# A change to a kernel

A Trainium2 kernel in raw Bass. Each change is traced through the code before it is run; then its result is given, and at the end why.

## The inputs

From the reference program:

~~~python
kernel_name = 'mk_macaron_d1_jaxref_r8_a9ba8a'
_drawn_inputs = setup_inputs
def setup_inputs(seed: int=0):
    np.random.seed(seed)
    _w = jnp.asarray
    def _L0_attn_setup():
        import jax, jax.numpy as jnp
        import numpy as np
        NUM_HEADS = 16
        key = jax.random.key(seed)
        x = jax.random.normal(key, (4, 256, 128), dtype=jnp.float32)
        return {'x': x}
    _L0_attn_in = _L0_attn_setup()
    def _L0_ffn_setup():
        import jax, jax.numpy as jnp
        import numpy as np
        D_MODEL = 128
        NUM_EXPERTS = 8
        TOP_K = 2
        B, S = (4, 256)
        key = jax.random.key(seed)
        ks = jax.random.split(key, 7)
        scale_in = 1.0 / np.sqrt(D_MODEL)
        scale_hid = 1.0 / np.sqrt(2 * D_MODEL)
        return {'x': jax.random.normal(ks[0], (B, S, D_MODEL), dtype=jnp.float32), 'Wg': jax.random.normal(ks[1], (D_MODEL, NUM_EXPERTS), dtype=jnp.float32) * scale_in, 'bg': jnp.zeros((NUM_EXPERTS,), dtype=jnp.float32), 'W1': jax.random.normal(ks[2], (NUM_EXPERTS, D_MODEL, 2 * D_MODEL), dtype=jnp.float32) * scale_in, 'b1': jnp.zeros((NUM_EXPERTS, 2 * D_MODEL), dtype=jnp.float32), 'W2': jax.random.normal(ks[3], (NUM_EXPERTS, 2 * D_MODEL, D_MODEL), dtype=jnp.float32) * scale_hid, 'b2': jnp.zeros((NUM_EXPERTS, D_MODEL), dtype=jnp.float32)}
    _L0_ffn_in = _L0_ffn_setup()
    _d = {'L0_attn_x': _L0_attn_in['x'], 'L0_ffn_Wg': _L0_ffn_in['Wg'], 'L0_ffn_bg': _L0_ffn_in['bg'], 'L0_ffn_W1': _L0_ffn_in['W1'], 'L0_ffn_b1': _L0_ffn_in['b1'], 'L0_ffn_W2': _L0_ffn_in['W2'], 'L0_ffn_b2': _L0_ffn_in['b2']}
    _x0 = _d['L0_attn_x']
    _d['L0_attn_x'] = jax.random.normal(jax.random.fold_in(jax.random.key(seed), 1), (16, 512, 128), dtype=_x0.dtype)
    del _x0
    return _d
def setup_inputs(seed=0):
    import zlib
    import numpy as np
    out = dict(_drawn_inputs(seed))
    spreads = {'L0_ffn_bg': (0.0, 0.1), 'L0_ffn_b1': (0.0, 0.1), 'L0_ffn_b2': (0.0, 0.1)}
    factors = {}
    for name, (base, spread) in spreads.items():
        noise = np.random.default_rng([zlib.crc32(name.encode()), seed]).standard_normal(out[name].shape)
        drawn = base * np.exp(spread * noise) if base else spread * noise
        out[name] = jnp.asarray(drawn.astype(out[name].dtype))
    for name, factor in factors.items():
        out[name] = (out[name] * factor).astype(out[name].dtype)
    return out
~~~

## The kernel

This version passes the check below. Parts that the changes do not touch are left out, as marked.

~~~python
from contextlib import ExitStack
import concourse.bass as bass
import numpy as np
from concourse import mybir
P = 128
S, T, D = 16, 512, 128
J = T // P
E, F = 8, 256
C = F // P
TOPK = 2
PARTS = 4
AHEAD = 2
H, HD = 16, 8
# ... lines 14 to 50 stand in the diff
    return c
# ... lines 52 to 59 stand in the diff
    with eng.Fori(1, n - 1) as i:
        body(i)
    body(n - 1)
def build(nc, x_in, wg_in, bg_in, w1_in, b1_in, w2_in, b2_in, const_in, gates_dram, out):
    with ExitStack() as ctx:
        def sb(name, shape, dt=F32):
            return ctx.enter_context(nc.sbuf_tensor(name, shape, dt))
        def sem(name):
            return ctx.enter_context(nc.semaphore(name))
        X = sb("X", [P, S * J * D])
# ... lines 70 to 75 left out
        b1 = sb("b1", [P, E * C])
        b2 = sb("b2", [PARTS * E, D])
        b2_high = sb("b2_high", [PARTS * E, D], F32R)
# ... lines 79 to 85 stand in the diff
        stats = sb("stats", [P, 2, J, 6])
        halves = sb("halves", [P, J, 2])
        apart = sb("apart", [P, J])
# ... lines 89 to 95 left out
        xnf = sb("xnf", [P, 2, J, D])
        xnT = sb("xnT", [P, T])
        xh, xl = sb("xh", [P, 2, T], F32R), sb("xl", [P, 2, T], F32R)
        logit_rows = sb("logit_rows", [P, P])
        lg = sb("lg", [P, J, E])
        before = sb("before", [P, J, E, E])
# ... lines 102 to 112 left out
        gateT = sb("gateT", [PARTS * E, 2, T], F32R)
        gate_rows = sb("gate_rows", [E, 2, T])
        hid = sb("hid", [P, 2, C, T])
# ... lines 116 to 152 stand in the diff
        xs_out = out.rearrange("s (p j) d -> p s (j d)", j=J)
        def tokens(s, j=0, n=J):
            return X[:, bass.ds((s * J + j) * D, n * D)]
        @block.sync
        def _(sp):
# ... lines 158 to 176 left out
            for p in range(2):
                def body(i):
                    for u in range(2):
                        s = i * 2 + u
                        if p == 1 and not (isinstance(i, int) and s == 0):
                            store(s - 1)
                        if not (isinstance(i, int) and s == S - 1):
                            if p == 0 and isinstance(i, int) and s == 0:
# ... lines 185 to 194 stand in the diff
        def norm_stats(dve, a, s, n, u):
            for j in range(J):
                nc.vector.bn_stats(stats[:, u, j, :], tokens(s, j, 1)).then_inc(sm[a + "stats"], 1)
        def norm_rows(dve, a, s, n, u, into, free):
# ... lines 199 to 202 left out
            for j in range(J):
                to, rows = into(tokens(s, j, 1), u, j)
# ... lines 205 to 227 left out
        def norm_powers(pool, a, n, u):
            pool.wait_ge(sm[a + "vare"], n + 1)
            nc.gpsimd.tensor_tensor(rstd[:, u, :], vare[:, :], each(MINUS_HALF), ALU.pow).then_inc(sm[a + "rstd"], 1)
        def norm_pool(pool, a, n, u):
            norm_means(pool, a, n, u)
# ... lines 233 to 254 stand in the diff
            ins.then_inc(sm["f_logits"], 1)
        def ffn_turn_logits(pe, n):
            pe.wait_ge(sm["f_logit_rows"], n + 1)
            nc.tensor.transpose(ps[:, routing_bank(n), P:2 * P], logit_rows[:, :], ident).then_inc(sm["f_logits_turned"], 1)
        def ffn_turn_gates(pe, n):
            pe.wait_ge(sm["f_parts"], n + 1)
            for j in range(J):
                ins = nc.tensor.transpose(ps[0:PARTS * E, routing_bank(n), j * P:(j + 1) * P],
                                          gate_parts[:, j, :, :].rearrange("p k e -> p (k e)"), ident)
            ins.then_inc(sm["f_gturned"], 1)
# ... lines 265 to 269 left out
        def ffn_tensor(pe, p):
            def hidden(n, u, e, c):
# ... lines 272 to 274 left out
                at = slice(c * P, (c + 1) * P)
                o = ps[:, C * (e % 2) + c, :]
                reached(pe, sm["f_relu"], (n * E + e - 2) * C + c + 1)
                nc.tensor.matmul(o, W1h[:, e, at], xh[:, u, :], start=True, stop=False)
                nc.tensor.matmul(o, W1h[:, e, at], xl[:, u, :], start=False, stop=False)
# ... lines 280 to 286 stand in the diff
            def expert(n, u, e):
                m, o = n * E + e, ps[:, OUTPUT[u], :]
                for c in range(C):
                    pe.wait_ge(sm["f_high"], m * C + c + 1)
                    nc.tensor.matmul(o, W2h[:, e, c, :], gh[:, e % 2, c, :], start=False, stop=False)
                    nc.tensor.matmul(o, W2l[:, e, c, :], gh[:, e % 2, c, :], start=False, stop=False)
                for c, low in ((1, "f_low_dve"), (0, "f_low_pool")):
                    pe.wait_ge(sm[low], m + 1)
                    ins = nc.tensor.matmul(o, W2h[:, e, c, :], gl[:, e % 2, c, :], start=False,
                                           stop=(e == E - 1 and c == 0))
                ins.then_inc(sm["f_expert"], 1)
            def body(i):
                for u in range(2):
# ... lines 300 to 303 left out
                    for e in range(E):
# ... lines 305 to 318 left out
                        if e == 5 and later:
                            ffn_logits(pe, n + 2)
                        if e == 6 and later:
# ... lines 322 to 332 stand in the diff
                nc.tensor.transpose(ps[:, TURN, 0:E * C], b1r[:, :], ident[0:E * C, 0:E * C]).then_inc(sm["b1_turned"], 1)
                ffn_logits(pe, 0)
# ... lines 335 to 363 left out
        def halve_b2(dve):
            rows = slice(0, PARTS * E)
# ... lines 366 to 369 left out
            nc.vector.tensor_scalar(b2_low[:, :], b2_low[:, :], K[rows, B2_LOW:B2_LOW + 1], None, ALU.mult).then_inc(sm["b2_scaled"], 1)
            dve.wait_ge(sm["b2_scaled"], 1)
            nc.vector.scalar_tensor_tensor(b2p[:, :], b2_high[:, :].bitcast(F32), K[rows, B2_HIGH:B2_HIGH + 1], b2_low[:, :],
                                           ALU.mult, ALU.add).then_inc(sm["b2_set"], 1)
# ... lines 374 to 380 stand in the diff
                                    bg[:, :].unsqueeze(1).to_broadcast([P, J, E]), ALU.add).then_inc(sm["f_lg"], 1)
            dve.wait_ge(sm["f_lg"], n + 1)
# ... lines 383 to 406 left out
        def ffn_halve_gates(dve, n):
            dve.wait_ge(sm["f_gate"], n + 1)
            nc.vector.tensor_copy(gate_parts[:, :, 1:PARTS:2, :].bitcast(F32R),
                                  gate_parts[:, :, 0:1, :].to_broadcast([P, J, 2, E])).then_inc(sm["f_gate_high"], 1)
            dve.wait_ge(sm["f_gate_high"], n + 1)
            nc.vector.tensor_tensor(gate_parts[:, :, 2, :], gate_parts[:, :, 0, :], gate_parts[:, :, 1, :],
                                    ALU.subtract).then_inc(sm["f_parts"], 1)
        def ffn_norm_rows(dve, s, n, u):
            norm_rows(dve, "f_", s, n, u, lambda rows, u, j: (xnf[:, u, j, :], rows), [("f_turned", n - 1)])
        def ffn_vector(dve, p):
# ... lines 417 to 437 left out
            def body(i):
                for u in range(2):
# ... lines 440 to 444 left out
                    for e in range(E):
# ... lines 446 to 470 left out
                        if p == 0 and last:
                            if e == 1:
# ... lines 473 to 483 stand in the diff
                first_half_of_w1(dve)
                second_half_of_w1(dve)
                ffn_low_rows(dve, 0, 0)
                dve.wait_ge(sm["small_in"], 16 * 7)
                ffn_ranking(dve, 0)
                ffn_gating(dve, 0)
                ffn_halve_gates(dve, 0)
                halve_b2(dve)
# ... lines 492 to 498 stand in the diff
            low(p * S, 0)
            pairs_of_sequences(dve, body)
            add(S - 1, p * S + S - 1, 1)
# ... lines 502 to 511 stand in the diff
            nc.scalar.activation(logit_rows[:, :], ps[:, routing_bank(n), 0:P], ACT.Copy).then_inc(sm["f_logit_rows"], 1)
        def ffn_weights(act, n):
            act.wait_ge(sm["f_below"], n + 1)
            reached(act, sm["f_picked"], n)
            nc.scalar.activation(weight[:, :, :], below[:, :, :], ACT.Exp).then_inc(sm["f_weight"], 1)
        def ffn_copy_gates(act, n, u):
            act.wait_ge(sm["f_gturned"], n + 1)
            reached(act, sm["f_expert"], (n - 1) * E)
            nc.scalar.activation(gateT[:, u, :], ps[0:PARTS * E, routing_bank(n), :], ACT.Copy).then_inc(sm["f_gateT"], 1)
            reached(act, sm["f_gates_stored"], 16 * (n - 1))
            nc.scalar.activation(gate_rows[:, u, :], ps[0:E, routing_bank(n), :], ACT.Copy).then_inc(sm["f_gate_rows"], 1)
        def ffn_scalar(act, p):
# ... lines 524 to 566 left out
            if p == 0:
                ffn_copy_rows(act, 0, 0)
                ffn_copy_high(act, 0, 0)
                act.wait_ge(sm["b1_turned"], 1)
                nc.scalar.activation(b1[:, :], ps[:, TURN, 0:E * C], ACT.Copy).then_inc(sm["b1_set"], 1)
# ... lines 572 to 579 stand in the diff
            ffn_copy_rows(act, p * S + 1, 1)
            ffn_copy_high(act, p * S + 1, 1)
# ... lines 582 to 585 left out
        def ffn_ties(pool, n):
# ... lines 587 to 594 left out
        def ffn_gpsimd(pool, p):
# ... lines 596 to 601 left out
            def body(i):
                for u in range(2):
# ... lines 604 to 606 left out
                    for e in range(E):
# ... lines 608 to 615 left out
                        if later and e == 2:
                            norm_powers(pool, "f_", n + 2, u)
                        if later and e == 7:
# ... lines 619 to 625 stand in the diff
                ffn_ties(pool, 0)
                second_half_of_w2(pool)
                norm_pool(pool, "f_", 1, 1)
# ... lines 629 to 841 stand in the diff
            ffn_gpsimd(pool, 1)
# ... lines 843 to 853 stand in the diff
        def _(act):
            act.dma_start(K[:, :], const_in).then_inc(sm["const_in"], 16)
            act.dma_start(W1[:, :, :], w1_in.rearrange("e d f -> d e f")).then_inc(sm["w1_in"], 16)
            act.dma_start(W2[:, :, :, :], w2_in.rearrange("e (c p) d -> p e c d", c=C)).then_inc(sm["w2_in"], 16)
            ffn_scalar(act, 0)
            attn_scalar(act)
            ffn_scalar(act, 1)
# ... lines 861 to 867 stand in the diff
            ffn_vector(dve, 1)
def kernel(**inputs):
# ... lines 870 to 880 left out
~~~

## The check

Each version is built for the chip and then run in the instruction-level simulator with its race detector on. The run must end, and the outputs must be finite and agree with the reference within bounds. A version can fail by a data race, a semaphore race, a deadlock, NaN or inf, wrong values, a read of memory that it has not written, or a refusal by the build. The simulator fills memory that was never written with NaN and refuses most reads of bytes that still belong to an earlier tile. The race detector takes semaphore waits and drains, with what follows from them, as order. Queue order serves between TensorE's matmuls and transposes, except in the row-tile case below; on another engine it does not order a compute instruction's write after an earlier compute instruction's read, whatever the distance. It also counts as data races, when nothing orders them, two engines on one PSUM bank and 32-partition quadrant, reads included; two matmuls from different row tiles of one tiling mode into one bank and quadrant; and two Pool instructions in which different Q7 cores both read or both write the same 16 partitions, the cores being counted from each operand's start partition. A wait on an engine's compute instruction covers its earlier compute instructions. Most reads of SBUF or PSUM bytes last written under another tensor's name are refused, padding included.

## Change 1, to the kernel above

~~~diff
--- before.py
+++ after.py
@@ -14,37 +14,28 @@
 Q = 4
 G = H // Q
 W = P // Q
-STAGES = J * 2
-REP = W // HD
+UNITS = J * 2
+RING = 8
+SIDES = 2
 EPS = 1e-5
 CENTRED = float(T)
 SCORE = 1.0 / CENTRED ** 2
-UNIT_ROWS = 4096.0
+UNIT = 4096.0
 SHIFT = 50.0
 F32, F16, BF16 = mybir.dt.float32, mybir.dt.float16, mybir.dt.bfloat16
 F32R = mybir.dt.float32r
 ALU = mybir.AluOpType
 ACT = mybir.ActivationFunctionType
 AX = mybir.AxisListType
-IDENT, BLOCK, TRI = 0, P, 2 * P
-KEY_LO, QUERY_LO, SHIFT_ROW, KEEP_EVEN, UNIT_EVEN, KEEP_ODD, UNIT_ODD, MINUS_HALF, MINUS_SHIFT, B2_HIGH, B2_LOW, HALF, APART, PER_COLUMN, EPSILON = range(
-    TRI + E * E, TRI + E * E + 15)
-NCONST = TRI + E * E + 15
+IDENT, TRI = 0, P
+MINUS_HALF, B2_HIGH, B2_LOW, HALF, APART, PER_COLUMN, EPSILON = range(TRI + E * E, TRI + E * E + 7)
+NCONST = TRI + E * E + 7
 def constants():
     c = np.zeros((P, NCONST), np.float32)
     row = np.arange(P)
-    quadrant, copy = row // W, row % W // HD
     c[:, IDENT:IDENT + P] = np.eye(P)
-    c[:, BLOCK:BLOCK + P] = (quadrant[:, None] == quadrant[None, :]) & (copy == 0)[:, None]
     c[:, TRI:TRI + E * E] = (np.arange(E)[None, :] < np.arange(E)[:, None]).reshape(-1)
-    c[:, KEY_LO] = -1.0 * (copy == 1)
-    c[:, QUERY_LO] = -1.0 * (copy >= 2)
-    c[:, SHIFT_ROW] = -1.0 / (UNIT_ROWS * HD) * (copy == 3)
-    for odd, keep, unit in ((0, KEEP_EVEN, UNIT_EVEN), (1, KEEP_ODD, UNIT_ODD)):
-        c[:, keep] = (quadrant % 2 == odd) & (copy < 3)
-        c[:, unit] = UNIT_ROWS * ((quadrant % 2 == odd) & (copy == 3))
     c[:, MINUS_HALF] = -0.5
-    c[:, MINUS_SHIFT] = -SHIFT
     c[:, HALF], c[:, APART], c[:, PER_COLUMN], c[:, EPSILON] = 0.5, D / 4.0, 1.0 / D, EPS
     c[:, B2_HIGH] = (E <= row) & (row < 3 * E)
     c[:, B2_LOW] = (3 * E <= row) & (row < 4 * E)
@@ -52,8 +43,6 @@
 def reached(eng, sem, value):
     if not isinstance(value, int) or value > 0:
         eng.wait_ge(sem, value)
-def groups_after(g):
-    return S * G - 1 - g if isinstance(g, int) else S * G
 def pairs_of_sequences(eng, body):
     n = S // 2
     body(0)
@@ -79,7 +68,8 @@
         b2_low = sb("b2_low", [PARTS * E, D])
         b2p = sb("b2p", [PARTS * E, D], F32R)
         K = sb("K", [P, NCONST])
-        block_bf = sb("block_bf", [P, P], BF16)
+        ident16 = sb("ident16", [P, P], F16)
+        ones = sb("ones", [P, P])
         ident = K[:, IDENT:IDENT + P]
         def const(n):
             return K[:, n:n + 1]
@@ -116,37 +106,36 @@
         gated = sb("gated", [P, 2, C, T])
         gh, gl = sb("gh", [P, 2, C, T], F32R), sb("gl", [P, 2, C, T], F32R)
         yT = sb("yT", [P, T])
-        xna = sb("xna", [P, 2, J, H, REP, HD])
-        value = sb("value", [P, 2, J, H, W])
-        negsum = sb("negsum", [P, 1])
-        cent = sb("cent", [P, T])
-        high = sb("high", [P, T], F16)
-        square = sb("square", [P, T], BF16)
-        keys = sb("keys", [P, T], F16)
-        part = sb("part", [P, T], F16)
-        key_even = sb("key_even", [P, 2, T], F16)
-        key_odd = sb("key_odd", [P, 2, T], F16)
-        query = sb("query", [P, 2, T], F16)
-        probs = sb("probs", [P, STAGES // 2, 2, T])
-        ring = [probs[:, k, :, :] for k in range(STAGES // 2)] + [rows[:, k, :, :] for rows in (hid, gated) for k in range(2)]
-        mixed = sb("mixed", [P, 2, T])
-        gates_on_all = [probs[:, :, :, :].rearrange("p r o t -> p (r o t)").rearrange("p (e t) -> p e t", e=E),
-                        xna[:, :, :, :, :, :].rearrange("p u j h r i -> p (u j h r i)").rearrange("p (e t) -> p e t", e=E)]
-        W2 = xna[:, 0, :, :, :, :].rearrange("p j h r i -> p (j h r i)").rearrange("p (e c d) -> p e c d", e=E, c=C)
-        recip = sb("recip", [P, J, Q])
-        normed = sb("normed", [P, J, Q, HD])
+        xna = sb("xna", [P, 2, J, D])
+        cent = sb("cent", [P, J, D])
+        square = sb("square", [P, J * H, HD])
+        norms = sb("norms", [P, J * H])
+        kq = sb("kq", [P, 2, 2, T], F16)
+        value = sb("value", [P, 2, SIDES, J, G // SIDES, Q, W])
+        probs = sb("probs", [P, RING // 2, 2, T])
+        wide = sb("wide", [P, E * T])
+        rows16 = wide[:, :].bitcast(F16).rearrange("p (u k h w) -> p u k h w", u=2, k=2, w=W)
+        ring = [probs[:, k, :, :] for k in range(RING // 2)] + [rows[:, k, :, :] for rows in (hid, gated) for k in range(2)]
+        mixed = sb("mixed", [P, T])
+        gates_on_all = [wide[:, :].rearrange("p (e t) -> p e t", e=E),
+                        probs[:, :, :, :].rearrange("p r o t -> p (r o t)").rearrange("p (e t) -> p e t", e=E)]
+        W2 = probs[:, 0:2, :, :].rearrange("p r o t -> p (r o t)").rearrange("p (e c d) -> p e c d", e=E, c=C)
+        recip = sb("recip", [P, SIDES, J * Q])
+        normed = sb("normed", [P, SIDES, J * Q, HD])
         ps = ctx.enter_context(nc.psum_tensor("ps", [P, 8, T], F32))
         OUTPUT = (4, 5)
         PREP, TURN = 6, 7
-        names = """const_in w1_in w2_in small_in x_first x_rest stored value_set block_set wg_cleared b1_turned b1_set
+        MIX, MISC = 6, 7
+        misc16 = ps[:, MISC, :].bitcast(F16)
+        names = """const_in w1_in w2_in small_in x_first x_rest stored value_set ident_set wg_cleared b1_turned b1_set
             w1_high w1_low w2_high w2_low b2_high_set b2_low_set b2_scaled b2_set
             f_halves f_apart f_mean f_spread f_between f_squares f_var f_vare f_rstd f_xn f_turned f_xnT f_xh f_xl f_logits f_logit_rows f_logits_turned f_lg f_before
             f_equal f_tied f_ranks f_rank f_top f_below f_weight f_picked f_total f_inv f_gate f_gate_high
             f_parts f_gturned f_gateT f_gate_rows f_gates_stored f_gates_ahead f_gates_rest
             f_stats f_hidden f_relu f_gated f_high f_low_dve f_low_pool f_expert
             f_output f_back f_added
-            a_stats a_halves a_apart a_mean a_spread a_between a_squares a_var a_vare a_rstd a_xn a_value a_turned a_sum a_cent a_high a_square a_norms a_keys a_part
-            a_keyed a_query a_scores a_probs a_mixed a_copied a_back a_recip a_normed a_added""".split()
+            a_stats a_halves a_apart a_mean a_spread a_between a_squares a_var a_vare a_rstd a_xn a_value a_means a_cent a_square a_cleared a_high a_low a_norms a_rows
+            a_turned a_operands a_scores a_probs a_mixed a_copied a_back a_recip a_normed a_added""".split()
         sm = {n: sem(n) for n in names}
         block = ctx.enter_context(nc.Block())
         xs_in = x_in.rearrange("s (p j) d -> p s (j d)", j=J)
@@ -185,10 +174,10 @@
                                 sp.wait_ge(sm["w2_low"], 1)
                             spread_gates(p * S + s + 1, 1 - u)
                 if p == 1:
-                    sp.wait_ge(sm["a_mixed"], S * G * STAGES)
                     sp.wait_ge(sm["a_turned"], S * G)
-                    sp.wait_ge(sm["a_value"], S)
                 spread_gates(p * S, 0)
+                if p == 1:
+                    sp.wait_ge(sm["a_mixed"], S * G * J)
                 pairs_of_sequences(sp, body)
             store(S - 1)
             sp.wait_ge(sm["stored"], 16 * S)
@@ -233,22 +222,26 @@
             norm_variances(pool, a, n)
             norm_powers(pool, a, n, u)
         def routing_bank(n):
-            return OUTPUT[0] if isinstance(n, int) and n % S == 0 else TURN
+            return OUTPUT[0] if isinstance(n, int) and n == 0 else TURN
+        def rows_bank(n):
+            return MISC if isinstance(n, int) and n == S else PREP
         def ffn_turn(pe, n, u):
             pe.wait_ge(sm["f_xn"], n + 1)
             reached(pe, sm["f_xl"], n)
             if isinstance(n, int) and n == S:
-                pe.wait_ge(sm["a_query"], S * G)
+                pe.wait_ge(sm["a_operands"], S * G - 1)
+            if isinstance(n, int) and n == S + 1:
+                pe.wait_ge(sm["a_copied"], S * G // SIDES)
             for j in range(J):
-                ins = nc.tensor.transpose(ps[:, PREP, j * P:(j + 1) * P], xnf[:, u, j, :], ident)
+                ins = nc.tensor.transpose(ps[:, rows_bank(n), j * P:(j + 1) * P], xnf[:, u, j, :], ident)
             ins.then_inc(sm["f_turned"], 1)
         def ffn_logits(pe, n):
             pe.wait_ge(sm["f_xnT"], n + 1)
             reached(pe, sm["f_gate_rows"], n)
             if isinstance(n, int) and n == S:
-                pe.wait_ge(sm["a_copied"], S * G - 1)
+                pe.wait_ge(sm["a_normed"], S * G // SIDES - 1)
             if isinstance(n, int) and n == S + 1:
-                pe.wait_ge(sm["a_normed"], S * G)
+                pe.wait_ge(sm["a_normed"], S * G // SIDES)
             for j in range(J):
                 ins = nc.tensor.matmul(ps[j * W:(j + 1) * W, routing_bank(n), 0:P], WG[:, :], xnT[:, j * P:(j + 1) * P],
                                        start=True, stop=True)
@@ -280,7 +273,7 @@
                 nc.tensor.matmul(o, W1l[:, e, at], xh[:, u, :], start=False, stop=True).then_inc(sm["f_hidden"], 1)
             def biases(n, u):
                 pe.wait_ge(sm["f_gateT"], n + 1)
-                if isinstance(n, int) and n % S == 0:
+                if isinstance(n, int) and n == 0:
                     pe.wait_ge(sm["f_gate_rows"], n + 1)
                 reached(pe, sm["f_added"], n - 1)
                 nc.tensor.matmul(ps[:, OUTPUT[u], :], b2p[:, :], gateT[:, u, :], start=True, stop=False)
@@ -322,11 +315,11 @@
                             ffn_turn_logits(pe, n + 2)
                         if p == 0 and last:
                             if e == 4:
-                                attn_turn(pe, 0, 0, 0, 0)
-                            if e == 6:
-                                attn_norms(pe, 0)
+                                pe.wait_ge(sm["f_gate_rows"], S)
+                                attn_means(pe, 0)
                             if e == 7:
-                                attn_turn(pe, 1, 0, 0, 1)
+                                pe.wait_ge(sm["a_cent"], 1)
+                                attn_turn(pe, 0)
             if p == 0:
                 ffn_turn(pe, 0, 0)
                 pe.wait_ge(sm["small_in"], 16 * 7)
@@ -374,7 +367,7 @@
         def ffn_low_rows(dve, n, u):
             dve.wait_ge(sm["f_xh"], n + 1)
             reached(dve, sm["f_hidden"], (n - 1) * E * C)
-            nc.vector.tensor_tensor(xl[:, u, :], ps[:, PREP, :], xh[:, u, :].bitcast(F32), ALU.subtract).then_inc(sm["f_xl"], 1)
+            nc.vector.tensor_tensor(xl[:, u, :], ps[:, rows_bank(n), :], xh[:, u, :].bitcast(F32), ALU.subtract).then_inc(sm["f_xl"], 1)
         def ffn_ranking(dve, n):
             dve.wait_ge(sm["f_logits_turned"], n + 1)
             nc.vector.tensor_tensor(lg[:, :, :], ps[:, routing_bank(n), P:2 * P].rearrange("p (j w) -> p j w", w=W)[:, :, 0:E],
@@ -473,11 +466,15 @@
                                 dve.wait_ge(sm["f_added"], 1)
                                 norm_stats(dve, "a_", 0, 0, 0)
                             if e == 3:
-                                attn_norm_rows(dve, 0, 0)
+                                attn_norm_rows(dve, 0)
+                            if e == 4:
+                                attn_centre(dve, 0)
                             if e == 5:
-                                attn_centre(dve, 0)
+                                attn_halves(dve, 0)
                             if e == 6:
-                                attn_operands(dve, 0, 0)
+                                attn_shift(dve, 0)
+                            if e == 7:
+                                attn_operands(dve, 0)
             if p == 0:
                 norm_stats(dve, "f_", 0, 0, 0)
                 ffn_norm_rows(dve, 0, 0, 0)
@@ -492,7 +489,7 @@
                 norm_stats(dve, "f_", 1, 1, 1)
                 ffn_norm_rows(dve, 1, 1, 1)
             else:
-                dve.wait_ge(sm["a_added"], S * G)
+                dve.wait_ge(sm["a_added"], S * G // SIDES)
             ffn_low_rows(dve, p * S + 1, 1)
             ffn_ranking(dve, p * S + 1)
             gate_hidden(p * S, 0, 0)
@@ -502,10 +499,10 @@
         def ffn_copy_rows(act, n, u):
             act.wait_ge(sm["f_turned"], n + 1)
             reached(act, sm["f_logits"], n)
-            nc.scalar.activation(xnT[:, :], ps[:, PREP, :], ACT.Copy).then_inc(sm["f_xnT"], 1)
+            nc.scalar.activation(xnT[:, :], ps[:, rows_bank(n), :], ACT.Copy).then_inc(sm["f_xnT"], 1)
         def ffn_copy_high(act, n, u):
             reached(act, sm["f_hidden"], (n - 1) * E * C)
-            nc.scalar.activation(xh[:, u, :], ps[:, PREP, :], ACT.Copy).then_inc(sm["f_xh"], 1)
+            nc.scalar.activation(xh[:, u, :], ps[:, rows_bank(n), :], ACT.Copy).then_inc(sm["f_xh"], 1)
         def ffn_copy_logits(act, n):
             act.wait_ge(sm["f_logits"], n + 1)
             reached(act, sm["f_logits_turned"], n)
@@ -572,8 +569,8 @@
                 ffn_copy_logits(act, 0)
                 first_half_of_w2(act)
                 ffn_weights(act, 0)
-            ffn_copy_gates(act, p * S, 0)
             if p == 0:
+                ffn_copy_gates(act, 0, 0)
                 act.wait_ge(sm["b1_set"], 1)
             relu(p * S, 0)
             relu(p * S, 1)
@@ -619,7 +616,9 @@
                             ffn_ties(pool, n + 2)
                         if p == 0 and last and e == 1:
                             norm_pool(pool, "a_", 0, 0)
-                        if p == 0 and last and e == 5:
+                        if p == 0 and last and e == 2:
+                            attn_clear_rows(pool)
+                        if p == 0 and last and e == 4:
                             attn_square_rows(pool, 0)
             if p == 0:
                 norm_pool(pool, "f_", 0, 0)
@@ -629,213 +628,242 @@
             ffn_ties(pool, p * S + 1)
             low(p * S, 0)
             pairs_of_sequences(pool, body)
-        def attn_turn(pe, g, s, u, hg):
+        def attn_means(pe, s):
+            pe.wait_ge(sm["a_xn"], s + 1)
+            for j in range(J):
+                ins = nc.tensor.matmul(ps[:, MISC, 0:D], ones[:, :], xna[:, s % 2, j, :], start=(j == 0), stop=(j == J - 1))
+            ins.then_inc(sm["a_means"], 1)
+        def attn_turn(pe, g):
+            s, hg = g // G, g % G
             if hg == 0:
-                pe.wait_ge(sm["a_xn"], s + 1)
-            reached(pe, sm["a_query"], g)
-            for j in range(J):
-                rows = xna[:, u, j, hg * Q:(hg + 1) * Q, :, :].rearrange("p q r i -> p (q r i)")
-                ins = nc.tensor.transpose(ps[:, PREP, j * P:(j + 1) * P], rows, ident)
+                pe.wait_ge(sm["a_rows"], s + 1)
+            for k in range(2):
+                for j in range(J):
+                    rows = rows16[:, s % 2, k, j * H + hg * Q:j * H + (hg + 1) * Q, :].rearrange("p h w -> p (h w)")
+                    ins = nc.tensor.transpose(misc16[:, k * T + j * P:k * T + (j + 1) * P], rows, ident16[:, :])
             ins.then_inc(sm["a_turned"], 1)
-        def attn_norms(pe, g):
-            pe.wait_ge(sm["a_square"], g + 1)
-            nc.tensor.matmul(ps[:, PREP, :], block_bf[:, :], square[:, :], start=True, stop=True).then_inc(sm["a_norms"], 1)
         def attn_tensor(pe):
-            def scores(g, b, kk):
-                j, half = kk // 2, kk % 2
-                if kk == 0:
-                    pe.wait_ge(sm["a_query"], g + 1)
-                reached(pe, sm["a_probs"], g * STAGES + kk - 1)
-                at = slice(half * 2 * W, (half + 1) * 2 * W)
-                for odd, keyed in enumerate((key_even, key_odd)):
-                    ins = nc.tensor.matmul(ps[:, 2 * (kk % 2) + odd, :], keyed[at, b, j * P:(j + 1) * P], query[at, b, :],
+            def scores(n):
+                g, j, half = n // UNITS, n % UNITS // 2, n % 2
+                if n % UNITS == 0:
+                    pe.wait_ge(sm["a_operands"], g + 1)
+                reached(pe, sm["a_probs"], n - 2)
+                for odd in range(2):
+                    q = 2 * half + odd
+                    at = slice(q * W, (q + 1) * W)
+                    ins = nc.tensor.matmul(ps[:, 2 * (n % 3) + odd, :], kq[at, g % 2, 0, j * P:(j + 1) * P], kq[at, g % 2, 1, :],
                                            start=True, stop=True)
                 ins.then_inc(sm["a_scores"], 1)
-            def mix(g, s, u, b, hg, kk):
-                j, half = kk // 2, kk % 2
-                if kk == 0:
+            def mix(g, j):
+                s, hg = g // G, g % G
+                side, m = hg % SIDES, hg // SIDES
+                if hg == 0 and j == 0:
                     pe.wait_ge(sm["a_value"], s + 1)
-                    reached(pe, sm["a_copied"], g - 1)
-                pe.wait_ge(sm["a_probs"], g * STAGES + kk + 1)
-                for odd in range(2):
-                    q = 2 * half + odd
-                    ins = nc.tensor.matmul(ps[q * W:(q + 1) * W, 4 + b, :], value[:, u, j, hg * Q + q, :],
-                                           ring[kk][:, odd, :], start=(j == 0), stop=(j == J - 1))
+                if side == 0 and j == 0:
+                    reached(pe, sm["a_copied"], g // SIDES)
+                pe.wait_ge(sm["a_probs"], g * UNITS + 2 * j + 2)
+                for q in range(Q):
+                    ins = nc.tensor.matmul(ps[q * W:(q + 1) * W, MIX, :], value[:, s % 2, side, j, m, q, :],
+                                           ring[(g * UNITS + 2 * j + q // 2) % RING][:, q % 2, :],
+                                           start=(side == 0 and j == 0), stop=(side == SIDES - 1 and j == J - 1))
                 ins.then_inc(sm["a_mixed"], 1)
-            def back(g, b):
-                pe.wait_ge(sm["a_copied"], g + 1)
-                reached(pe, sm["a_normed"], g)
+            def back(m):
+                pe.wait_ge(sm["a_copied"], m + 1)
                 for j in range(J):
-                    ins = nc.tensor.transpose(ps[:, TURN, j * P:(j + 1) * P], mixed[:, b, j * P:(j + 1) * P], ident)
+                    ins = nc.tensor.transpose(ps[:, MISC, j * P:(j + 1) * P], mixed[:, j * P:(j + 1) * P], ident)
                 ins.then_inc(sm["a_back"], 1)
-            def body(i):
-                for t in range(2 * G):
-                    g, u, hg, b = i * 2 * G + t, t // G, t % G, t % 2
-                    first = isinstance(i, int) and i * 2 * G + t == 0
-                    last = isinstance(i, int) and i * 2 * G + t == S * G - 1
-                    for kk in range(STAGES):
-                        if kk < STAGES - 2:
-                            scores(g, b, kk + 2)
-                        elif not last:
-                            scores(g + 1, 1 - b, kk + 2 - STAGES)
-                        if kk % 2 == 1:
-                            mix(g, i * 2 + u, u, b, hg, kk - 1)
-                            mix(g, i * 2 + u, u, b, hg, kk)
-                        if kk == 2 and not last:
-                            attn_norms(pe, g + 1)
-                        if kk == 4 and not first:
-                            back(g - 1, 1 - b)
-                        if kk == 6 and not last and not (isinstance(i, int) and i * 2 * G + t == S * G - 2):
-                            attn_turn(pe, g + 2, i * 2 + (t + 2) // G, (t + 2) // G % 2, (t + 2) % G)
-                        if groups_after(g) == 1 and kk == 7:
-                            ffn_turn(pe, S, 0)
-                        if groups_after(g) == 0 and kk == 1:
-                            ffn_logits(pe, S)
-                        if groups_after(g) == 0 and kk == 3:
-                            ffn_turn_logits(pe, S)
             pe.wait_ge(sm["f_relu"], S * E * C)
-            scores(0, 0, 0)
-            scores(0, 0, 1)
+            scores(0)
+            scores(1)
             ffn_back(pe, S - 1, 1)
             pe.wait_ge(sm["f_added"], S)
-            pairs_of_sequences(pe, body)
-            ffn_turn_gates(pe, S)
-            back(S * G - 1, 1)
-        def attn_centre(dve, g):
+            for g in range(S * G):
+                for k in range(UNITS):
+                    n = g * UNITS + k
+                    if n + 2 < S * G * UNITS:
+                        scores(n + 2)
+                    if k % 2 == 0 and n >= 2:
+                        mix((n - 2) // UNITS, (n - 2) % UNITS // 2)
+                    if k == 1 and g + 1 < S * G:
+                        reached(pe, sm["a_normed"], g // SIDES)
+                        if g % G == 2 and g // G + 1 < S:
+                            pe.wait_ge(sm["a_cent"], g // G + 2)
+                        attn_turn(pe, g + 1)
+                    if k == 4 and g % SIDES == 0 and g > 0:
+                        pe.wait_ge(sm["a_operands"], g + 2)
+                        back(g // SIDES - 1)
+                    if k == 4 and g % G == 1 and g // G + 1 < S:
+                        pe.wait_ge(sm["a_operands"], g + 2)
+                        attn_means(pe, g // G + 1)
+                    if g == S * G - 3 and k == 4:
+                        ffn_turn(pe, S, 0)
+                    if g == S * G - 2 and k == 7:
+                        ffn_logits(pe, S)
+                    if g == S * G - 1 and k == 1:
+                        ffn_turn_logits(pe, S)
+                    if g == S * G - 1 and k == 6:
+                        ffn_turn_gates(pe, S)
+            mix(S * G - 1, J - 1)
+            pe.wait_ge(sm["f_gate_rows"], S + 1)
+            back(S * G // SIDES - 1)
+        def attn_norm_rows(dve, s):
+            norm_rows(dve, "a_", s, s, s % 2, lambda rows, u, j: (xna[:, u, j, :], rows),
+                      [("a_means", s - 1), ("a_value", s - 1)])
+        def attn_centre(dve, s):
+            dve.wait_ge(sm["a_xn"], s + 1)
+            dve.wait_ge(sm["a_means"], s + 1)
+            reached(dve, sm["a_square"], s)
+            nc.vector.scalar_tensor_tensor(cent[:, :, :], xna[:, s % 2, :, :], CENTRED,
+                                           ps[:, MISC, 0:D].unsqueeze(1).to_broadcast([P, J, D]),
+                                           ALU.mult, ALU.subtract).then_inc(sm["a_cent"], 1)
+        def attn_halves(dve, s):
+            keys, queries = rows16[:, s % 2, 0, :, :], rows16[:, s % 2, 1, :, :]
+            heads = cent[:, :, :].rearrange("p j d -> p (j d)").rearrange("p (h i) -> p h i", i=HD)
+            twice = heads.unsqueeze(2).to_broadcast([P, J * H, 2, HD])
+            dve.wait_ge(sm["a_cent"], s + 1)
+            reached(dve, sm["a_turned"], (s - 1) * G)
+            nc.vector.tensor_copy(queries[:, :, 0:2 * HD].rearrange("p h (r i) -> p h r i", r=2), twice).then_inc(sm["a_high"], 1)
+            nc.vector.tensor_copy(keys[:, :, :].rearrange("p h (a b i) -> p h a b i", a=2, b=2)[:, :, :, 0, :], twice)
+            dve.wait_ge(sm["a_high"], s + 1)
+            nc.vector.tensor_tensor(keys[:, :, HD:2 * HD], heads, queries[:, :, 0:HD], ALU.subtract).then_inc(sm["a_low"], 1)
+            dve.wait_ge(sm["a_low"], s + 1)
+            nc.vector.tensor_copy(queries[:, :, 2 * HD:3 * HD], keys[:, :, HD:2 * HD])
+        def attn_shift(dve, s):
+            dve.wait_ge(sm["a_square"], s + 1)
+            nc.vector.tensor_reduce(norms[:, :], square[:, :, :], AX.X, ALU.add).then_inc(sm["a_norms"], 1)
+            dve.wait_ge(sm["a_norms"], s + 1)
+            if s == 0:
+                dve.wait_ge(sm["a_cleared"], 2)
+            nc.vector.tensor_scalar(rows16[:, s % 2, 1, :, 3 * HD:3 * HD + 1], norms[:, :].unsqueeze(2), -1.0 / UNIT,
+                                    -SHIFT * CENTRED ** 2 / UNIT, ALU.mult, ALU.add).then_inc(sm["a_rows"], 1)
+        def attn_operands(dve, g):
             dve.wait_ge(sm["a_turned"], g + 1)
-            nc.vector.reduce_sum(negsum[:, :], ps[:, PREP, :], AX.X, negate=True).then_inc(sm["a_sum"], 1)
-            dve.wait_ge(sm["a_sum"], g + 1)
-            reached(dve, sm["a_square"], g)
-            nc.vector.tensor_scalar(cent[:, :], ps[:, PREP, :], CENTRED, negsum[:, :], ALU.mult, ALU.add).then_inc(sm["a_cent"], 1)
-        def attn_operands(dve, g, b):
-            dve.wait_ge(sm["a_cent"], g + 1)
-            nc.vector.tensor_copy(high[:, :], cent[:, :]).then_inc(sm["a_high"], 1)
-            dve.wait_ge(sm["a_high"], g + 1)
-            nc.vector.scalar_tensor_tensor(keys[:, :], high[:, :], const(KEY_LO), cent[:, :],
-                                           ALU.mult, ALU.add).then_inc(sm["a_keys"], 1)
-            nc.vector.scalar_tensor_tensor(part[:, :], high[:, :], const(QUERY_LO), cent[:, :],
-                                           ALU.mult, ALU.add).then_inc(sm["a_part"], 1)
-            dve.wait_ge(sm["a_keys"], g + 1)
-            reached(dve, sm["a_scores"], (g - 1) * STAGES)
-            nc.vector.tensor_scalar(key_even[:, b, :], keys[:, :], const(KEEP_EVEN), const(UNIT_EVEN), ALU.mult, ALU.add)
-            nc.vector.tensor_scalar(key_odd[:, b, :], keys[:, :], const(KEEP_ODD), const(UNIT_ODD), ALU.mult, ALU.add).then_inc(sm["a_keyed"], 1)
-            dve.wait_ge(sm["a_part"], g + 1)
-            dve.wait_ge(sm["a_norms"], g + 1)
-            nc.vector.scalar_tensor_tensor(query[:, b, :], ps[:, PREP, :], const(SHIFT_ROW), part[:, :],
-                                           ALU.mult, ALU.add).then_inc(sm["a_query"], 1)
-        def attn_norm_rows(dve, s, u):
-            def copies(rows, u, j):
-                rows = rows.rearrange("p (h i) -> p h i", i=HD).unsqueeze(2).to_broadcast([P, H, REP, HD])
-                return xna[:, u, j, :, :, :], rows
-            norm_rows(dve, "a_", s, s, u, copies, [("a_turned", (s - 1) * G), ("a_value", s - 1)])
+            reached(dve, sm["a_scores"], (g - 1) * UNITS)
+            nc.vector.tensor_copy(kq[:, g % 2, :, :].rearrange("p k t -> p (k t)"), misc16[:, :]).then_inc(sm["a_operands"], 1)
         def attn_vector(dve):
-            def copy(g, b):
-                dve.wait_ge(sm["a_mixed"], g * STAGES + STAGES)
-                reached(dve, sm["a_back"], g - 1)
-                nc.vector.tensor_copy(mixed[:, b, :], ps[:, 4 + b, :]).then_inc(sm["a_copied"], 1)
-            def finish(g, s, hg):
-                dve.wait_ge(sm["a_back"], g + 1)
-                back = ps[:, TURN, :].rearrange("p (j q w) -> p j q w", j=J, q=Q)
-                nc.vector.reciprocal(recip[:, :, :], back[:, :, :, HD]).then_inc(sm["a_recip"], 1)
-                dve.wait_ge(sm["a_recip"], g + 1)
-                nc.vector.tensor_tensor(normed[:, :, :, :], back[:, :, :, 0:HD],
-                                        recip[:, :, :].unsqueeze(3).to_broadcast([P, J, Q, HD]), ALU.mult).then_inc(sm["a_normed"], 1)
-                dve.wait_ge(sm["a_normed"], g + 1)
-                rows = tokens(s).rearrange("p (j d) -> p j d", j=J)[:, :, hg * Q * HD:(hg + 1) * Q * HD]
-                nc.vector.tensor_tensor(rows, rows, normed[:, :, :, :].rearrange("p j q i -> p j (q i)"),
-                                        ALU.add).then_inc(sm["a_added"], 1)
-            def body(i):
-                for t in range(2 * G):
-                    g, s, u, hg, b = i * 2 * G + t, i * 2 + t // G, t // G, t % G, t % 2
-                    first = isinstance(i, int) and i * 2 * G + t == 0
-                    last = isinstance(i, int) and i * 2 * G + t == S * G - 1
-                    if not last:
-                        attn_centre(dve, g + 1)
-                    if not first:
-                        copy(g - 1, 1 - b)
-                    if not last:
-                        attn_operands(dve, g + 1, 1 - b)
-                    if groups_after(g) == 0:
-                        ffn_low_rows(dve, S, 0)
-                        ffn_ranking(dve, S)
-                    if not first:
-                        finish(g - 1, i * 2 + (t - 1) // G, (t - 1) % G)
-                    if not (isinstance(i, int) and s == S - 1):
-                        if hg == 0:
-                            norm_stats(dve, "a_", s + 1, s + 1, 1 - u)
-                        if hg == 1:
-                            attn_norm_rows(dve, s + 1, 1 - u)
-                    if groups_after(g) == 2:
-                        dve.wait_ge(sm["a_added"], 2 * G)
-                        norm_stats(dve, "f_", 0, S, 0)
-                    if groups_after(g) == 1:
-                        ffn_norm_rows(dve, 0, S, 0)
-                        norm_stats(dve, "f_", 1, S + 1, 1)
-                    if groups_after(g) == 0:
-                        ffn_gating(dve, S)
-                        ffn_halve_gates(dve, S)
-                        ffn_norm_rows(dve, 1, S + 1, 1)
+            def copy(m):
+                dve.wait_ge(sm["a_mixed"], (m + 1) * SIDES * J)
+                reached(dve, sm["a_back"], m)
+                nc.vector.tensor_copy(mixed[:, :], ps[:, MIX, :]).then_inc(sm["a_copied"], 1)
+            def finish(m):
+                s, half = m * SIDES // G, m % (G // SIDES)
+                dve.wait_ge(sm["a_back"], m + 1)
+                back = ps[:, MISC, :].rearrange("p (h w) -> p h w", w=W)
+                rows = tokens(s).rearrange("p (j d) -> p j d", j=J)
+                for side in range(SIDES):
+                    at = side * (HD + 1)
+                    ins = nc.vector.reciprocal(recip[:, side, :], back[:, :, at + HD])
+                ins.then_inc(sm["a_recip"], 1)
+                dve.wait_ge(sm["a_recip"], m + 1)
+                for side in range(SIDES):
+                    at = side * (HD + 1)
+                    ins = nc.vector.tensor_tensor(normed[:, side, :, :], back[:, :, at:at + HD],
+                                                  recip[:, side, :].unsqueeze(2).to_broadcast([P, J * Q, HD]), ALU.mult)
+                ins.then_inc(sm["a_normed"], 1)
+                dve.wait_ge(sm["a_normed"], m + 1)
+                for side in range(SIDES):
+                    at = (half * SIDES + side) * Q * HD
+                    ins = nc.vector.tensor_tensor(rows[:, :, at:at + Q * HD], rows[:, :, at:at + Q * HD],
+                                                  normed[:, side, :, :].rearrange("p (j q) i -> p j (q i)", j=J), ALU.add)
+                ins.then_inc(sm["a_added"], 1)
             dve.wait_ge(sm["f_added"], S)
-            pairs_of_sequences(dve, body)
-            copy(S * G - 1, 1)
-            finish(S * G - 1, S - 1, G - 1)
+            for g in range(S * G):
+                s, hg = g // G, g % G
+                more = s + 1 < S
+                if g % SIDES == 0 and g > 0:
+                    copy(g // SIDES - 1)
+                if g + 1 < S * G:
+                    attn_operands(dve, g + 1)
+                if hg == 0 and more:
+                    norm_stats(dve, "a_", s + 1, s + 1, (s + 1) % 2)
+                if hg == 1 and more:
+                    attn_norm_rows(dve, s + 1)
+                if hg == 2 and more:
+                    attn_halves(dve, s + 1)
+                if g % SIDES == 0 and g > 0:
+                    finish(g // SIDES - 1)
+                if hg == 1 and more:
+                    attn_centre(dve, s + 1)
+                if hg == 2 and more:
+                    attn_shift(dve, s + 1)
+                if g == S * G - 5:
+                    dve.wait_ge(sm["a_added"], 2 * G // SIDES)
+                    norm_stats(dve, "f_", 0, S, 0)
+                if g == S * G - 4:
+                    ffn_norm_rows(dve, 0, S, 0)
+                    norm_stats(dve, "f_", 1, S + 1, 1)
+                if g == S * G - 3:
+                    ffn_low_rows(dve, S, 0)
+                    ffn_norm_rows(dve, 1, S + 1, 1)
+                if g == S * G - 1:
+                    ffn_ranking(dve, S)
+                    ffn_gating(dve, S)
+                    ffn_halve_gates(dve, S)
+            copy(S * G // SIDES - 1)
+            finish(S * G // SIDES - 1)
         def attn_scalar(act):
-            def body(i):
-                for t in range(2 * G):
-                    g = i * 2 * G + t
-                    for kk in range(STAGES):
-                        act.wait_ge(sm["a_scores"], g * STAGES + kk + 1)
-                        reached(act, sm["a_mixed"], (g - 1) * STAGES + kk + 1)
-                        nc.scalar.activation(ring[kk], ps[:, 2 * (kk % 2):2 * (kk % 2) + 2, :], ACT.Exp,
-                                             bias=const(MINUS_SHIFT), scale=SCORE).then_inc(sm["a_probs"], 1)
-                        if groups_after(g) == 0 and kk == 0:
-                            ffn_copy_rows(act, S, 0)
-                            ffn_copy_high(act, S, 0)
-                        if groups_after(g) == 0 and kk == 2:
-                            ffn_copy_logits(act, S)
-                        if groups_after(g) == 0 and kk == 6:
-                            ffn_weights(act, S)
-            pairs_of_sequences(act, body)
-        def attn_square_rows(pool, g):
-            pool.wait_ge(sm["a_cent"], g + 1)
-            reached(pool, sm["a_norms"], g)
-            nc.gpsimd.tensor_tensor(square[:, :], cent[:, :], cent[:, :], ALU.mult).then_inc(sm["a_square"], 1)
+            for n in range(S * G * UNITS):
+                act.wait_ge(sm["a_scores"], n + 1)
+                reached(act, sm["a_mixed"], (n - RING) // 2 + 1)
+                bank = 2 * (n % 3)
+                nc.scalar.activation(ring[n % RING], ps[:, bank:bank + 2, :], ACT.Exp, scale=SCORE).then_inc(sm["a_probs"], 1)
+                if n == (S * G - 3) * UNITS + 5:
+                    ffn_copy_rows(act, S, 0)
+                    ffn_copy_high(act, S, 0)
+                if n == (S * G - 1) * UNITS:
+                    ffn_copy_logits(act, S)
+                if n == (S * G - 1) * UNITS + 4:
+                    ffn_weights(act, S)
+            ffn_copy_gates(act, S, 0)
+        def attn_clear_rows(pool):
+            pool.wait_ge(sm["f_gated"], (S - 1) * E * C)
+            nc.gpsimd.memset(rows16[:, :, :, :, 3 * HD:], 0.0).then_inc(sm["a_cleared"], 1)
+            pool.wait_ge(sm["a_cleared"], 1)
+            for u in range(2):
+                ins = nc.gpsimd.memset(rows16[:, u, 0, :, 3 * HD:3 * HD + 1], UNIT)
+            ins.then_inc(sm["a_cleared"], 1)
+        def attn_square_rows(pool, s):
+            pool.wait_ge(sm["a_cent"], s + 1)
+            reached(pool, sm["a_norms"], s)
+            rows = cent[:, :, :].rearrange("p j d -> p (j d)")
+            nc.gpsimd.tensor_tensor(square[:, :, :].rearrange("p h i -> p (h i)"), rows, rows, ALU.mult).then_inc(sm["a_square"], 1)
         def attn_gpsimd(pool):
-            def values_due(s):
+            def values(s):
                 pool.wait_ge(sm["a_xn"], s + 1)
-                reached(pool, sm["a_mixed"], (s - 1) * G * STAGES)
-            def values(u):
-                for j in range(J):
-                    ins = nc.gpsimd.tensor_copy(value[:, u, j, :, 0:HD], xna[:, u, j, :, 0, :])
+                reached(pool, sm["a_mixed"], (s - 1) * G * J)
+                for side in range(SIDES):
+                    at = side * (HD + 1)
+                    rows = xna[:, s % 2, :, :].rearrange("p j (m r c) -> p (j m) r c", m=G // SIDES, r=SIDES)[:, :, side, :]
+                    ins = nc.gpsimd.tensor_copy(
+                        value[:, s % 2, side, :, :, :, at:at + HD].rearrange("p j m q i -> p (j m) q i"),
+                        rows.rearrange("p a (q i) -> p a q i", i=HD))
                 ins.then_inc(sm["a_value"], 1)
-            def body(i):
-                for t in range(2 * G):
-                    g, s, u, hg = i * 2 * G + t, i * 2 + t // G, t // G, t % G
-                    more = not (isinstance(i, int) and s == S - 1)
-                    if hg == 2 and more:
-                        values_due(s + 1)
-                    if not (isinstance(i, int) and i * 2 * G + t == S * G - 1):
-                        attn_square_rows(pool, g + 1)
-                    if hg == 0 and more:
-                        norm_pool(pool, "a_", s + 1, 1 - u)
-                    if hg == 2 and more:
-                        values(1 - u)
-                    if groups_after(g) == 2:
-                        norm_pool(pool, "f_", S, 0)
-                    if groups_after(g) == 1:
-                        norm_pool(pool, "f_", S + 1, 1)
-                    if groups_after(g) == 0:
-                        ffn_ties(pool, S)
-            values_due(0)
             values(0)
-            pairs_of_sequences(pool, body)
+            for g in range(S * G):
+                s, hg = g // G, g % G
+                more = s + 1 < S
+                if hg == 0 and more:
+                    norm_pool(pool, "a_", s + 1, (s + 1) % 2)
+                if hg == 1 and more:
+                    attn_square_rows(pool, s + 1)
+                if hg == 2 and more:
+                    values(s + 1)
+                if g == S * G - 5:
+                    norm_pool(pool, "f_", S, 0)
+                if g == S * G - 4:
+                    norm_pool(pool, "f_", S + 1, 1)
+                if g == S * G - 1:
+                    ffn_ties(pool, S)
         @block.gpsimd
         def _(pool):
             nc.gpsimd.memset(WG[:, :], 0.0).then_inc(sm["wg_cleared"], 1)
-            nc.gpsimd.memset(value[:, :, :, :, :], 0.0).then_inc(sm["value_set"], 1)
+            nc.gpsimd.memset(ones[:, :], 1.0)
+            nc.gpsimd.memset(value[:, :, :, :, :, :, :], 0.0).then_inc(sm["value_set"], 1)
             pool.wait_ge(sm["value_set"], 1)
-            nc.gpsimd.memset(value[:, :, :, :, HD:HD + 1], 1.0).then_inc(sm["value_set"], 1)
-            pool.wait_ge(sm["value_set"], 2)
+            for side in range(SIDES):
+                at = side * (HD + 1) + HD
+                nc.gpsimd.memset(value[:, :, side, :, :, :, at:at + 1], 1.0).then_inc(sm["value_set"], 1)
+            pool.wait_ge(sm["value_set"], 1 + SIDES)
             pool.wait_ge(sm["const_in"], 16)
             ffn_gpsimd(pool, 0)
             attn_gpsimd(pool)
@@ -843,11 +871,9 @@
         @block.tensor
         def _(pe):
             pe.wait_ge(sm["const_in"], 16)
-            pe.wait_ge(sm["block_set"], 1)
+            pe.wait_ge(sm["ident_set"], 1)
             ffn_tensor(pe, 0)
             attn_tensor(pe)
-            pe.wait_ge(sm["a_probs"], S * G * STAGES)
-            pe.wait_ge(sm["a_copied"], S * G)
             ffn_tensor(pe, 1)
             ffn_back(pe, 2 * S - 1, 1)
         @block.scalar
@@ -861,7 +887,7 @@
         @block.vector
         def _(dve):
             dve.wait_ge(sm["const_in"], 16)
-            nc.vector.tensor_copy(block_bf[:, :], K[:, BLOCK:BLOCK + P]).then_inc(sm["block_set"], 1)
+            nc.vector.tensor_copy(ident16[:, :], ident).then_inc(sm["ident_set"], 1)
             dve.wait_ge(sm["x_first"], 16)
             ffn_vector(dve, 0)
             attn_vector(dve)
~~~

### Trace

1. Hunks in order.
 - Constants: `BLOCK` and the key/query masks go; `UNITS=8`, `RING=8`, `SIDES=2`.
 - Buffers: `ident16` and `ones` are new; `xna` shrinks; `cent`, `square`, `norms`, `kq`, `value` and `wide` are new or reshaped; `rows16` views `wide` as fp16; `gates_on_all` becomes `wide` and `probs`; `W2` moves into `probs`.
 - Banks: scores use 0 to 5, `MIX`=6, `MISC`=7.
 - sync: `a_mixed` wait moves after `spread_gates(S, 0)`; `a_value` wait goes.
 - FFN: `rows_bank`, `routing_bank` and the waits for n = S and S+1 change; the last FFN sequence hosts the attention prologue.
 - Setup: two ones columns in `value`; `ident_set` replaces `block_set`; two PE waits after attention go.

2. Space. `wide` adds 16 KiB and `xna` drops 12 KiB. Operand arrays drop from 10 KiB (`high`, `square`, `keys`, `part`, three fp16 pairs) to 6 KiB of `kq` and `square`; `mixed` drops 2 KiB. The net growth is nil or negative, so no sum is needed.

3. View sizes. `wide` holds 4096 fp32, or 8192 fp16, and 2·2·64·32 = 8192. `W2` takes 2·2·512 = 2048 elements, and 8·2·128 = 2048. `value` holds 2·2·4·2·4·32 = 4096 elements. All agree.

4. Does the Pool clear of `wide` race with gate reads? `attn_clear_rows` waits `f_gated` ≥ (S-1)·E·C, which finishes sequence 14, the last user of slot 0. Sequence 15 uses slot 1, `probs`. The two memsets on the unit column are separated by `pool.wait_ge(sm["a_cleared"], 1)`, and DVE waits for 2 before the shift write. `attn_halves` writes columns 0 to 23 and the clear starts at 24, so they are disjoint.

5. Can the first exponentials overwrite `probs` while sequence 15 still gates from it? Score 0 is issued after `ffn_tensor(pe, 0)`, whose `expert` waits on `f_high`, itself downstream of the gating. The body that places `expert` is left out in part; from the printed waits the order holds.

6. Bank 7 at the prologue. `attn_means(pe, 0)` follows `pe.wait_ge(sm["f_gate_rows"], S)`, after the last routing read. `attn_turn(pe, 0)` follows `a_cent` ≥ 1, DVE's read of the means, and `a_rows` ≥ 1. The transposes are fp16 in and fp16 out in contiguous even runs, the form in which the Trainium skill's PSUM page says each element lands at its own address.

7. Attention PE loop, g = 0. At k = 0, `scores(2)` goes to banks 4 and 5 after `f_added` ≥ S. At k = 1, `reached(pe, sm["a_normed"], g // SIDES)` has value 0 and is skipped; `attn_turn(pe, 1)` waits for nothing on bank 7 beyond that line. Is `kq` group 0 already read from bank 7? `scores(0)` waited `a_operands` ≥ 1, so yes. At k = 2, 4 and 6 come mix(0,0), mix(0,1), mix(0,2).

8. g = 1. At k = 0 comes mix(0,3). At k = 1, `a_normed` value 1//2 = 0, skipped; `attn_turn(2)` follows `scores` of group 1, which waited `a_operands` ≥ 2. At k = 4, `attn_means(pe, 1)` waits `a_operands` ≥ 3, supplied by DVE at its g = 1 from `attn_turn(2)`. This advances.

9. g = 2. At k = 0 PE issues `scores(18)` and mix(1,3), raising `a_mixed` to 8. At k = 1 it reaches `reached(pe, sm["a_normed"], g // SIDES)` with value 2//2 = 1. Who makes `a_normed` 1? Only `finish`: its loop over sides assigns `ins`, and `ins.then_inc(sm["a_normed"], 1)` stands outside that loop, so one increment per m. `finish(0)` starts with `dve.wait_ge(sm["a_back"], m + 1)`, which is 1.

10. Who makes `a_back` 1? Only `back(m)`, on PE. Its call is `if k == 4 and g % SIDES == 0 and g > 0:` ending in `back(g // SIDES - 1)`. For g = 0 the condition fails; g = 1 is odd; the first call is g = 2, k = 4, `back(0)`. That stands three k steps after the wait at g = 2, k = 1, on the same engine stream. No other `back` call precedes it; the one after the loop is for m = 31.

11. Does another engine rescue it? DVE at g = 2 runs `copy(0)` (`a_mixed` ≥ 8 is met) and then `attn_operands(dve, 3)`, waiting `a_turned` ≥ 4. That fourth turn is `attn_turn(pe, 3)`, which stands behind PE's blocked wait. So DVE stops as well, before `finish(0)`. ACT continues until its scores run out; Pool stops soon after. The cycle is PE on `a_normed`, then `finish(0)`, then `back(0)`, later on PE.

12. Is the counting misread? `ffn_logits` for n = S, at g = 62, k = 7, waits `S * G // SIDES - 1` = 31, which equals `finish(0)` to `finish(30)`, with `back(30)` at k = 4 of that same g. So `a_normed` counts finished pairs, and after `finish(0)` it is 1. At an odd g such as 3 the value 3//2 = 1 is sound; at every even g from 2 the wait asks for a pair whose turn back is still to be issued. The count confirms the block.

13. The remaining places, briefly. `mix` starts only at side 0, j = 0 in each quadrant, and side 1 accumulates on the same columns. The final `mix` waits all `a_probs`, replacing the removed wait; `back(31)` waits `a_copied` 32. `ffn_turn(S)` in bank 7 would be covered by `a_operands` 63, but the run does not get there.

14. Weighing. The accesses before g = 2 close on printed waits. The wait at g = 2, k = 1 can never be met on any schedule, since its only supplier, `finish(0)`, needs `back(0)`, which follows the wait on PE's queue. The forecast is a hang early in attention.

Verdict before the run: it deadlocks (chance of passing: 4 in 100).

### Result

The version deadlocked.

~~~text
DeadlockException: Deadlock detected!
simulate(): machine quiescent with 14 timeline(s) still parked — deadlock:
  Core 0: DVE waits for PE, PE waits for DVE.
  The program has branches, so an instruction said to be still to come may never run.
  Core 0: DVE is stuck at I-11977 (EventSemaphore, just before kernel.py:742): a_turned (Sem189) is 3 and must be >= 4. PE I-2793 (Matmult, kernel.py:643) would add 1, but comes 8 instructions after I-2785, where PE is stuck; 60 more instructions would add to it.
  Core 0: PE is stuck at I-2785 (EventSemaphore, just before kernel.py:643
~~~

## Trying a fix

Steps 9 to 11 found it: DVE needs `a_turned` 4 but has 3; PE is parked before that turn, its message cut. The bound must be `(g - 1) // SIDES`. At g = 62 it no longer covers `ffn_low_rows(dve, S, 0)`'s read of bank 7, so `f_xl` must.

~~~diff
--- before.py
+++ after.py
@@ -686,5 +686,7 @@
                         mix((n - 2) // UNITS, (n - 2) % UNITS // 2)
                     if k == 1 and g + 1 < S * G:
-                        reached(pe, sm["a_normed"], g // SIDES)
+                        reached(pe, sm["a_normed"], (g - 1) // SIDES)
+                        if g == S * G - 2:
+                            pe.wait_ge(sm["f_xl"], S + 1)
                         if g % G == 2 and g // G + 1 < S:
                             pe.wait_ge(sm["a_cent"], g // G + 2)
~~~

Even g now waits only for `finish(g // 2 - 2)`, already supplied; odd g keeps its bound, which covers the preceding `back`. At g = 62, `f_xl` 17 follows `ffn_turn(pe, S, 0)` at g = 61 through ACT's copies and DVE's subtraction, none needing turn 63. This also orders those bank reads before it. The remaining risk is the second FFN handover, partly in left-out lines and never reached by the first run. Chance of passing: 77 in 100.

The patched version passed the check.

The pass confirms the two lines together; no run tested the `f_xl` wait alone, and the patched version was not run on a chip. The patch cures the fault and keeps the shared `MISC` bank and every part of the change. At g = 62 PE now holds turn 63 until DVE has read the FFN rows, order that the one bank requires. The handover, partly in left-out lines, passed too; the code shows no other place to mend.

## Why change 1 failed

An in-order engine cannot wait for an increment that depends on its own later instruction; the code's order of calls decides this. Before the change, turns wrote `PREP` and `back` wrote `TURN`, so no turn waited on `a_normed`. `ffn_turn(pe, S, 0)` came after the last attention turn, so none could overwrite its rows. With both in `MISC`, turn 63 must follow the readers of those rows, which the new bound alone would not ensure; `f_xl` covers ACT's copies too, since `ffn_low_rows` waits for `f_xh`. A chip would hang at the wait at g = 2 too (not run), since nothing but `finish` raises `a_normed`.

The trace in hindsight. The forecast of a hang was right, and by the real cause. Steps 9 to 11 decided it and hold; step 12's recount, that every even g from 2 asks too much, holds as well. Step 5 rested partly on left-out lines; the patched version passed with no report against it. Step 13 looked only at the write of `ffn_turn(pe, S, 0)` into bank 7, not at `attn_turn(pe, 63)` overwriting it before its readers; in the failing version the wait for 31 would have ordered that, had it been reachable.

To carry over. When a wait is added ahead of work in an unrolled loop, run its count at the first trips and check that the increment it needs does not depend on an instruction issued later in the same engine's stream. When such a wait is loosened, check which other reads of the shared bank it had also been ordering.
